# A change to a kernel

A Trainium2 kernel in raw Bass. Each change is traced through the code before it is run; then its result is given, and at the end why.

## The inputs

From the reference program:

~~~python
kernel_name = 'mk_adaln_d1_jaxref_r8_6333e3'
~~~

The reference program's inputs, by name, type and shape:

~~~text
L0_attn_x: float32 [16, 256, 128]
L0_attn_W_in: float32 [128, 512]
L0_attn_conv_w: float32 [256, 4]
L0_attn_conv_b: float32 [256]
L0_attn_W_x: float32 [256, 96]
L0_attn_W_dt: float32 [64, 256]
L0_attn_b_dt: float32 [256]
L0_attn_A_log: float32 [256, 16]
L0_attn_D: float32 [256]
L0_attn_W_out: float32 [256, 128]
L0_ffn_Wq: float32 [16, 64, 128]
L0_ffn_Wk: float32 [16, 64, 128]
L0_ffn_Wv: float32 [8, 64, 128]
L0_ffn_Ws: float32 [16, 8, 128]
L0_ffn_Wd: float32 [16, 8, 128]
L0_ffn_Wo: float32 [8, 128, 64]
L0_c: float32 [16, 128]
L0_wmod: float32 [128, 768]
~~~

## The kernel

This version passes the check below. Parts that the changes do not touch are left out, as marked.

~~~python
from contextlib import ExitStack
import concourse.bass as bass
import numpy as np
from concourse import mybir
F32 = mybir.dt.float32
BF16 = mybir.dt.bfloat16
ALU = mybir.AluOpType
ACT = mybir.ActivationFunctionType
AX = mybir.AxisListType
P = 128
NSEQ, L, DM = 16, 256, 128
DI, NS, NCONV, RK = 256, 16, 4, 64
H, DH, NE = 16, 64, 8
NP = NSEQ // 2
TP = 2 * L
NT = TP // P
HALF = DI // P
SLOTS = 2 * H
NCH = NS
EPS = 1e-5
def constants():
    p = np.arange(P)
    q, low = p // 32, p % 32
    ident = np.eye(P)
    mv = np.stack([(low // 16 == s) & (q == qq) & (low // 8 % 2 == b)
                   for s in range(2) for qq in range(4) for b in range(2)], 1)
    mo = np.stack([(low // 16 == b) & (q == qq) for b in range(2) for qq in range(4)], 1)
    thr = np.broadcast_to(6.0 - np.arange(NE), (P, NE))
    misc = np.broadcast_to([-0.5, 1.0], (P, 2))
    return np.concatenate([ident, mv, mo, thr, misc], 1).astype(np.float32)
class Signal:
    def __init__(self, sem, per):
        self.sem, self.per = sem, per
    def at(self, k, j):
        count = k * self.per + j
        return max(count, 0) if isinstance(count, int) else count
def grow(ap, axis, n):
    ap = ap.unsqueeze(axis)
    shape = list(ap.shape)
    shape[axis] = n
    return ap.to_broadcast(shape)
def build(nc, x, W_in, conv_w, conv_b, W_x, W_dt, b_dt, A_log, D, W_out, Wq, Wk, Wv, Ws, Wd, Wo, c_in, wmod, const, out):
    ctx = ExitStack()
    with ctx:
        def sb(name, shape, dt=F32):
            return ctx.enter_context(nc.sbuf_tensor(name, shape, dt))
        def sig(name, per=1):
            return Signal(ctx.enter_context(nc.semaphore("s_" + name)), per)
        bc_dram = nc.dram_tensor("bc_rows", [NP, 2 * NS, TP], F32).ap()
        x1_dram = nc.dram_tensor("x1_rows", [NP, P, NT, DM], F32).ap()
        gate_dram = nc.dram_tensor("gate_rows", [2, NSEQ, DM], F32).ap()
        cst = sb("cst", [P, P + 16 + 8 + 8 + 2])
        ident = cst[:, 0:128]
        mask_v = cst[:, 128:144]
        mask_o = cst[:, 144:152]
        thr = cst[:, 152:160]
        minus_half = cst[:, 160:161]
        one = cst[:, 161:162]
        w_in = sb("w_in", [P, 2 * DI])
        w_x = sb("w_x", [P, HALF, RK + 2 * NS])
        w_dt = sb("w_dt", [RK, DI])
        w_out = sb("w_out", [P, HALF, DM])
        cw = sb("cw", [P, HALF, NCONV])
        cb = sb("cb", [P, HALF])
        bdt = sb("bdt", [P, HALF])
        a_neg = sb("a_neg", [P, HALF, NS])
        d_skip = sb("d_skip", [P, HALF])
        m_qk = sb("m_qk", [P, H, DM])
        wv_t = sb("wv_t", [P, NE * DH])
        wg_t = sb("wg_t", [P, 2, NE, H])
        wo_t = sb("wo_t", [DH, NE, DM])
        mod_t = sb("mod_t", [P, 4, NSEQ])
        xa = sb("xa", [P, NT, DM])
        xn = sb("xn", [P, NT, DM])
        stat = sb("stat", [P, NT, 6])
        mv1 = sb("mv1", [P, NT, 2])
        ve1 = sb("ve1", [P, NT])
        rs1 = sb("rs1", [P, NT])
        cur1 = sb("cur1", [P, 2, 2])
        hT = sb("hT", [P, TP])
        xcp = sb("xcp", [P, HALF, 2, L + NCONV - 1])
        u = sb("u", [P, TP])
        thr_res = sb("thr_res", [P, TP])
        th_u = sb("th_u", [P, TP])
        sres1 = sb("sres1", [P, HALF, TP])
        sres2 = sb("sres2", [P, HALF, TP])
        xs = sb("xs", [P, HALF, TP])
        xdbl = sb("xdbl", [RK + 2 * NS, TP])
        lz = sb("lz", [P, HALF, TP])
        rz = sb("rz", [P, HALF, TP])
        dt2 = sb("dt2", [P, HALF, TP])
        dtx = sb("dtx", [P, HALF, TP])
        y = sb("y", [P, HALF, TP])
        dA = sb("dA", [P, 2, 2, 2, L])
        bx = sb("bx", [P, 3, 2, TP])
        Bb = sb("Bb", [P, 2, 2, TP])
        Cb = sb("Cb", [P, 2, 2, TP])
        xb = sb("xb", [P, NT, DM])
        ga = sb("ga", [P, 2, DM])
        x1 = sb("x1", [P, NT, DM])
        stat2 = sb("stat2", [P, NT, 6])
        mv2 = sb("mv2", [P, NT, 2])
        ve2 = sb("ve2", [P, NT])
        rs2 = sb("rs2", [P, NT])
        cur2 = sb("cur2", [P, 2, 2])
        hT2n = sb("hT2n", [P, TP])
        gall = rz[:, :, :].rearrange("p a t -> p (a t)").rearrange("p (e v n) -> p e v n", e=NE, v=2)
        thv = lz[:, 0, :].rearrange("p (e n) -> p e n", e=NE)
        mixn = lz[:, 1, :].rearrange("p (t e h) -> p t e h", t=NT, e=NE)
        beats = sb("beats", [P, NE - 1, P], BF16)
        score = sb("score", [P, NE, P], BF16)
        chosen = sb("chosen", [P, NE, 2, NT * H], BF16)
        mixT = sb("mixT", [P, 32, H])
        V2 = sb("V2", [P, 2, 32, DH])
        psb = V2[:, 0, :, :].rearrange("p r d -> p (r d)")
        P2 = sb("P2", [P, 32, DH])
        zT = P2[0:DH, :, :].rearrange("p r d -> p (r d)").rearrange("p (g r) -> p g r", r=32)
        bd = sb("bd", [P, 8, 16, H])
        bdo = bd[:, :, :, :].rearrange("p a c h -> p (a c h)").rearrange("p (r k e) -> p r k e", k=8, e=NE)
        v = sb("v", [P, 2, 32, DH])
        hT2 = sb("hT2", [P, TP])
        chosen_c = sb("chosen_c", [P, NE, NT * H], BF16)
        chosen_t = sb("chosen_t", [P, NE, 2 * H], BF16)
        qs = sb("qs", [P, 2, 2, L])
        nmax = sb("nmax", [P, 2, 2])
        Pm = sb("Pm", [P, 2, 2, L])
        PTs = sb("PTs", [P, 2, 2, L])
        lsum = sb("lsum", [P, 2, 2, H])
        attn = sb("attn", [P, 2, H, DH])
        rl = sb("rl", [P, 2 * H])
        mo = sb("mo", [P, NE, 2 * H])
        moT = sb("moT", [P, 32, NE])
        A2b = sb("A2b", [P, 32, DH])
        xr = sb("xr", [P, 2, DM])
        gb = sb("gb", [P, DM])
        ob = sb("ob", [P, 2, DM])
        wq_stage = V2[0:DH, :, :, :].rearrange("p s r d -> p (s r d)")[:, 0:H * DM].rearrange("p (h c) -> p h c", h=H)
        wk_stage = V2[0:DH, :, :, :].rearrange("p s r d -> p (s r d)")[:, H * DM:2 * H * DM].rearrange("p (h c) -> p h c", h=H)
        vst = v[:, :, :, :].rearrange("p s r d -> p (s r d)")
        wv_stage = vst[:, 0:512].rearrange("p (a c) -> p a c", a=4)
        ws_stage, wd_stage = vst[:, 512:640], vst[:, 640:768]
        wo_stage = vst[:, 768:1280].rearrange("p (e d) -> p e d", e=NE)
        wmod_stage = vst[:, 1280:2048]
        c_stage = vst[0:NSEQ, 2048:2176]
        cT, th_c, silu_c = vst[:, 2176:2192], vst[:, 2192:2208], vst[:, 2208:2224]
        g_raw, g_sign = vst[0:NSEQ, 2304:2560], vst[0:NSEQ, 2560:2816]
        g_abs = vst[0:NSEQ, 3072:3328]
        gate_rows = vst[0:NSEQ, 2816:3072].rearrange("n (g c) -> n g c", g=2)
        SETUP_DVE = 15
        def bank(name):
            return ctx.enter_context(nc.psum_tensor(name, [P, 512], F32))
        Y = [bank("Y0"), bank("Y1")]
        S = [bank("S0"), bank("S1")]
        Q, PT, O, X = bank("Q"), bank("PT"), bank("O"), bank("X")
        w_small = sig("w_small")
        su_pe, su_act, su_dve, su_gate, su_pool = sig("su_pe"), sig("su_act"), sig("su_dve"), sig("su_gate"), sig("su_pool")
        su_th = sig("su_th")
        s_xa, s_cur1, s_st1, s_mv1, s_ve1, s_rs1 = sig("xa", 16), sig("cur1"), sig("st1", 4), sig("mv1", 4), sig("ve1"), sig("rs1")
        s_xn, s_T1, s_hT, s_inp = sig("xn", 4), sig("T1"), sig("hT", 2), sig("inp", 4)
        s_xc, s_thr, s_sres, s_cv, s_thu, s_xs = sig("xc", 2), sig("thr", 2), sig("sres", 2), sig("cv", 8), sig("thu", 2), sig("xs", 2)
        s_xd, s_xds, s_bcw, s_zt, s_az, s_rz, s_ez, s_lz = (sig("xd"), sig("xds"), sig("bcw", 16), sig("zt", 2), sig("az", 2),
                                                           sig("rz", 2), sig("ez"), sig("lz"))
        s_dt, s_dtx, s_y0, s_sr2 = sig("dt"), sig("dtx"), sig("y0", 2), sig("sr2")
        s_bb = [sig("bb0", 64), sig("bb1", 64)]
        s_cb = [sig("cb0", 64), sig("cb1", 64)]
        s_dA, s_bm, s_scan, s_cm, s_ca, s_nr = (sig("dA", NCH), sig("bm", NCH), sig("scan", NCH), sig("cm", NCH), sig("ca", NCH),
                                                sig("nr", NCH))
        s_xb, s_ga, s_y1, s_y2, s_po, s_t1, s_x1, s_x1w = (sig("xb", 16), sig("ga", 16), sig("y1", 2), sig("y2"), sig("po"),
                                                           sig("t1"), sig("x1"), sig("x1w", 16))
        s_cur2, s_st2, s_mv2, s_ve2, s_rs2, s_xn2, s_T2, s_hTn = (sig("cur2"), sig("st2", 4), sig("mv2", 4), sig("ve2"),
                                                                  sig("rs2"), sig("xn2", 4), sig("T2"), sig("hTn", 2))
        s_gt, s_ga_sb, s_thv, s_score, s_chosen, s_sg, s_mix = (sig("gt", 2), sig("gall", 2), sig("thv"), sig("score", 22),
                                                                sig("chosen"), sig("sg"), sig("mix"))
        s_pp, s_ps, s_p2, s_mixT, s_bd, s_vm, s_v2 = (sig("pp", 4), sig("ps", 4), sig("p2"), sig("mixT"), sig("bd", 4),
                                                      sig("vm", 8), sig("v2", 8))
        s_v, s_hT2, s_cht, s_chc = sig("v", 2), sig("hT2"), sig("cht"), sig("chc")
        s_q, s_qs, s_sc, s_mx, s_ex, s_tp, s_pt, s_pv, s_oa = (sig("q", SLOTS // 2), sig("qs", SLOTS // 2), sig("sc", SLOTS), sig("mx", SLOTS),
                                                               sig("ex", SLOTS), sig("tp", SLOTS), sig("pt", SLOTS),
                                                               sig("pv", SLOTS), sig("oa", 8))
        s_xr, s_gb, s_rl, s_mo, s_moT, s_A2, s_bdo, s_z, s_zs, s_res, s_o1, s_ob, s_out = (
            sig("xr", 32), sig("gb", 32), sig("rl", 2), sig("mo", 2), sig("moT", 2), sig("A2", 2), sig("bdo", 2), sig("z", 8),
            sig("zs", 8), sig("res", 2), sig("o1", 2), sig("ob", 2), sig("out", 32))
        x_pairs = x.rearrange("(k s) (b t) c -> k t (s b) c", s=2, b=2)
        out_seqs = out.rearrange("n (b t) c -> n t b c", b=2)
        ENGINES = ("sync", "tensor", "scalar", "vector", "gpsimd")
        PLAN = {e: [] for e in ENGINES}
        def plan(time, *steps, **at):
            for step in steps:
                for e in ENGINES:
                    PLAN[e].append((at.get(e, time), step))
        plan(0.5, ("M2", "gate"))
        plan(1.0, ("M1", "start"))
        plan(1.5, ("M2", "project"))
        plan(2.5, ("M2", "residual"))
        plan(3.5, ("M2", "scale"))
        plan(1.5, ("A2b", "attn", 1))
        plan(2.0, ("A2b", "turn", 1))
        plan(4.5, ("M2", "transpose"), scalar=5.0)
        plan(4.5, ("A2b", "spread", 1))
        for j in range(4):
            plan(6.5 + j, ("A2b", "z", 1, j), scalar=7.0 + j)
        plan(5.5, ("A0", "gates", 0), scalar=6.0)
        plan(6.0, ("A0", "gates", 1), scalar=6.5)
        plan(10.5, ("A2b", "out", 1))
        for d in range(1, NE):
            plan(6.5 + d / 2, ("A0", "rank", d))
        plan(10.5, ("A0", "top2"), scalar=7.0)
        for j in range(4):
            plan(7.0 + j, ("A0", "values", j), scalar=7.5 + j)
        plan(11.5, ("A0", "turn"))
        plan(12.0, ("A0", "spread", 0))
        for rc in range(4):
            t = 13.0 + 2 * rc
            plan(t, ("A0", "mix", rc, 0), scalar=t + 0.5)
            plan(t + 1, ("A0", "mix", rc, 1), scalar=t + 1.5)
            if rc < 3:
                plan(t + 1, ("A0", "spread", rc + 1))
        plan(16.0, ("M0", "norm"))
        plan(17.0, ("M0", "scale"))
        plan(18.5, ("M0", "transpose"), scalar=19.0)
        plan(18.0, ("A2a", "attn", 0))
        plan(18.5, ("A2a", "turn", 0))
        plan(20.5, ("A2a", "spread", 0))
        for j in range(4):
            plan(22.5 + j, ("A2a", "z", 0, j), scalar=23.0 + j)
            plan(21.0 + j, ("M0", "project", j), vector=21.0 + j)
        plan(27.0, ("A2a", "out", 0), vector=27.5)
        plan(24.0, ("M0", "conv", 0), vector=23.5)
        plan(24.5, ("M0", "silu", 0))
        plan(26.0, ("M0", "conv", 1), vector=25.5)
        plan(26.5, ("M0", "silu", 1))
        plan(27.5, ("M0", "xdbl"))
        plan(28.5, ("M0", "dt", 0))
        plan(29.5, ("M0", "dt", 1))
        plan(30.5, ("M0", "log"))
        for c in range(NCH):
            t = 2.5 + (13 * c) // 8
            plan(t, ("M1", "chunk", c), vector=t + 1)
            plan(t + 2, ("M1", "times_c", c))
            plan(t + 4 if c < NCH - 1 else 31.0, ("M1", "sum", c))
        for e in ENGINES:
            PLAN[e].sort(key=lambda entry: entry[0])
        def steps(engine, time):
            return [step for t, step in PLAN[engine] if t == time]
        LAG = {"M0": 1, "M1": 0, "M2": -1, "A0": -1, "A1": -2, "A2a": -2, "A2b": -3}
        FIRST, LAST = -1, NP + 2
        LOOP_FROM, LOOP_TO = 3, NP - 1
        def is_pair(k):
            return not isinstance(k, int) or 0 <= k < NP
        def has(stage, b):
            return is_pair(b + LAG[stage])
        def run(eng, body):
            for b in range(FIRST, LOOP_FROM):
                body(b)
            with eng.Fori(LOOP_FROM, LOOP_TO) as b:
                body(b)
            for b in range(LOOP_TO, LAST + 1):
                body(b)
        block = ctx.enter_context(nc.Block())
        @block.sync
        def _(sp):
            loads = [(cst[:, :], const), (w_in[:, :], W_in), (w_x[:, :, :], W_x.rearrange("(a p) n -> p a n", p=P)),
                     (w_dt[:, :], W_dt), (w_out[:, :, :], W_out.rearrange("(a p) n -> p a n", p=P)),
                     (cw[:, :, :], conv_w.rearrange("(a p) n -> p a n", p=P)),
                     (cb[:, :], conv_b.rearrange("(a p) -> p a", p=P)), (bdt[:, :], b_dt.rearrange("(a p) -> p a", p=P)),
                     (a_neg[:, :, :], A_log.rearrange("(a p) n -> p a n", p=P)),
                     (d_skip[:, :], D.rearrange("(a p) -> p a", p=P)),
                     (c_stage, c_in), (wmod_stage, wmod),
                     (wq_stage, Wq.rearrange("h d c -> d h c")), (wk_stage, Wk.rearrange("h d c -> d h c")),
                     (wv_stage, Wv.rearrange("(a e) d c -> (e d) a c", e=2)),
                     (ws_stage, Ws.rearrange("h e c -> (h e) c")), (wd_stage, Wd.rearrange("h e c -> (h e) c")),
                     (wo_stage, Wo.rearrange("e f d -> f e d"))]
            with nc.allow_non_contiguous_dma(reason="three vectors of 256 values, channels on partitions"):
                for dst, src in loads:
                    sp.dma_start(dst, src).then_inc(w_small.sem, 16)
            sp.wait_ge(su_gate.sem, su_gate.at(0, 1))
            sp.dma_start(gate_dram.rearrange("g n c -> n g c"), gate_rows).then_inc(su_pool.sem, 16)
            def step(k, stage, name, *a):
                if (stage, name) == ("M0", "norm"):
                    sp.wait_ge(s_xn.sem, s_xn.at(k, 0))
                    sp.dma_start(xa[:, :, :], x_pairs[k]).then_inc(s_xa.sem, 16)
                elif (stage, name) == ("M0", "xdbl"):
                    sp.wait_ge(s_xds.sem, s_xds.at(k, 1))
                    sp.dma_start(bc_dram[k], xdbl[RK:RK + 2 * NS, :]).then_inc(s_bcw.sem, 16)
                elif (stage, name) == ("M1", "chunk"):
                    if a[0] % 2 == 0:
                        g = a[0] // 2
                        rows = bc_dram[k, 2 * g:2 * g + 2, :]
                        if g == 0:
                            sp.wait_ge(s_dtx.sem, s_dtx.at(k, 1))
                        else:
                            sp.wait_ge(s_bm.sem, s_bm.at(k, 2 * (g - 1)))
                        sp.dma_start(Bb[:, g % 2], grow(rows, 0, P)).then_inc(s_bb[g % 2].sem, 16)
                        rows = bc_dram[k, NS + 2 * g:NS + 2 * g + 2, :]
                        sp.wait_ge(s_cm.sem, s_cm.at(k, 2 * (g - 1)))
                        sp.dma_start(Cb[:, g % 2], grow(rows, 0, P)).then_inc(s_cb[g % 2].sem, 16)
                elif (stage, name) == ("M2", "gate"):
                    if isinstance(k, int) and k == 0:
                        sp.wait_ge(su_pool.sem, su_pool.at(0, 16))
                    sp.wait_ge(s_x1w.sem, s_x1w.at(k, 0))
                    sp.dma_start(xb[:, :, :], x_pairs[k]).then_inc(s_xb.sem, 16)
                    sp.wait_ge(s_t1.sem, s_t1.at(k, 0))
                    sp.dma_start(ga[:, :, :], grow(gate_pairs[k], 0, P)).then_inc(s_ga.sem, 16)
                elif (stage, name) == ("M2", "residual"):
                    sp.wait_ge(s_x1.sem, s_x1.at(k, 1))
                    sp.dma_start(x1_dram[k], x1[:, :, :]).then_inc(s_x1w.sem, 16)
                elif name == "attn":
                    s = a[0]
                    if isinstance(k, int):
                        sp.wait_ge(s_x1w.sem, s_x1w.at(k, 16))
                    sp.wait_ge(s_ob.sem, s_ob.at(k, s))
                    sp.dma_start(xr[:, :, :], x1_dram[k, :, 2 * s:2 * s + 2, :]).then_inc(s_xr.sem, 16)
                    sp.wait_ge(s_o1.sem, s_o1.at(k, s))
                    sp.dma_start(gb[:, :], grow(gate_seqs[2 * k + s], 0, P)).then_inc(s_gb.sem, 16)
                elif name == "out":
                    s = a[0]
                    sp.wait_ge(s_ob.sem, s_ob.at(k, s + 1))
                    sp.dma_start(out_seqs[2 * k + s], ob[:, :, :]).then_inc(s_out.sem, 16)
            gate_pairs = gate_dram[0].rearrange("(k s) c -> k s c", s=2)
            gate_seqs = gate_dram[1]
            def body(b):
                for i in range(2 * SLOTS):
                    for stage, *a in steps("sync", i / 2):
                        if has(stage, b):
                            step(b + LAG[stage], stage, *a)
            run(sp, body)
            sp.wait_ge(s_out.sem, s_out.at(NP, 0))
        @block.tensor
        def _(pe):
            pe.wait_ge(w_small.sem, w_small.at(0, 16 * 18))
            nc.tensor.transpose(X[:, 0:NSEQ], c_stage, ident[0:NSEQ, 0:NSEQ]).then_inc(su_pe.sem, 1)
            pe.wait_ge(su_act.sem, su_act.at(0, 1))
            for i in range(4):
                last = nc.tensor.transpose(X[:, i * P:(i + 1) * P], wv_stage[:, i, :], ident)
            last.then_inc(su_pe.sem, 1)
            pe.wait_ge(su_act.sem, su_act.at(0, 2))
            nc.tensor.transpose(X[:, 0:P], ws_stage, ident)
            nc.tensor.transpose(X[:, P:2 * P], wd_stage, ident).then_inc(su_pe.sem, 1)
            for i in range(2):
                pe.wait_ge(su_act.sem, su_act.at(0, 3 + i))
                for j in range(4):
                    last = nc.tensor.transpose(X[0:DH, j * P:(j + 1) * P], wo_stage[:, 4 * i + j, :], ident)
                last.then_inc(su_pe.sem, 1)
            for i in range(4):
                pe.wait_ge(su_act.sem, su_act.at(0, 5 + i))
                for j in range(4):
                    last = nc.tensor.matmul(X[:, j * P:(j + 1) * P], wq_stage[:, 4 * i + j, :], wk_stage[:, 4 * i + j, :],
                                            start=True, stop=True)
                last.then_inc(su_pe.sem, 1)
            pe.wait_ge(su_dve.sem, su_dve.at(0, 1))
            pe.wait_ge(su_act.sem, su_act.at(0, 9))
            for i, part in enumerate((0, 1, 3, 4)):
                last = nc.tensor.matmul(X[:, i * NSEQ:(i + 1) * NSEQ], wmod_stage[:, part * DM:(part + 1) * DM], silu_c,
                                        start=True, stop=True)
            last.then_inc(su_pe.sem, 1)
            pe.wait_ge(su_act.sem, su_act.at(0, 10))
            for i, part in enumerate((2, 5)):
                last = nc.tensor.matmul(X[0:NSEQ, i * DM:(i + 1) * DM], silu_c, wmod_stage[:, part * DM:(part + 1) * DM],
                                        start=True, stop=True)
            last.then_inc(su_pe.sem, 1)
            pe.wait_ge(su_dve.sem, su_dve.at(0, SETUP_DVE))
            freed = [None]
            def fill(b, frees, lag, j):
                if freed[0] is not None:
                    s, lag0, j0 = freed[0]
                    pe.wait_ge(s.sem, s.at(b + lag0, j0))
                freed[0] = (frees, lag, j)
            def step(b, stage, name, *a):
                lag = LAG[stage]
                k = b + lag
                if (stage, name) == ("M0", "transpose"):
                    fill(b, s_hT, lag, 2)
                    pe.wait_ge(s_xn.sem, s_xn.at(k, 4))
                    for t in range(NT):
                        last = nc.tensor.transpose(X[:, t * P:(t + 1) * P], xn[:, t, :], ident)
                    last.then_inc(s_T1.sem, 1)
                elif (stage, name) == ("M0", "project"):
                    m = a[0]
                    fill(b, (s_xc if m < 2 else s_sres), lag, m % 2 + 1)
                    pe.wait_ge(s_hT.sem, s_hT.at(k, 2))
                    nc.tensor.matmul(X[:, :], w_in[:, m * P:(m + 1) * P], hT[:, :], start=True, stop=True).then_inc(s_inp.sem, 1)
                elif (stage, name) == ("M0", "xdbl"):
                    fill(b, s_xds, lag, 1)
                    pe.wait_ge(s_xs.sem, s_xs.at(k, 2))
                    for m in range(HALF):
                        last = nc.tensor.matmul(X[0:RK + 2 * NS, :], w_x[:, m, :], xs[:, m, :], start=(m == 0), stop=(m == 1))
                    last.then_inc(s_xd.sem, 1)
                elif (stage, name) == ("M0", "dt"):
                    m = a[0]
                    fill(b, s_rz, lag, m + 1)
                    pe.wait_ge(s_xds.sem, s_xds.at(k, 1))
                    nc.tensor.matmul(X[:, :], w_dt[:, m * P:(m + 1) * P], xdbl[0:RK, :], start=True, stop=True).then_inc(s_zt.sem, 1)
                elif (stage, name) == ("M1", "sum"):
                    c = a[0]
                    m = c % 2
                    if c < 2:
                        pe.wait_ge(s_y1.sem, s_y1.at(k, m - 1))
                    pe.wait_ge(s_ca.sem, s_ca.at(k, c + 1))
                    nc.tensor.matmul(Y[m][:, :], ident, bx[:, c % 3, 0, :], start=(c < 2), stop=(c >= NCH - 2)).then_inc(s_nr.sem, 1)
                elif (stage, name) == ("M2", "project"):
                    fill(b, s_t1, lag, 1)
                    pe.wait_ge(s_y2.sem, s_y2.at(k, 1))
                    for t in range(NT):
                        for m in range(HALF):
                            last = nc.tensor.matmul(X[:, t * P:(t + 1) * P], y[:, m, t * P:(t + 1) * P], w_out[:, m, :],
                                                    start=(m == 0), stop=(m == 1))
                    last.then_inc(s_po.sem, 1)
                elif (stage, name) == ("M2", "transpose"):
                    fill(b, s_hTn, lag, 2)
                    pe.wait_ge(s_xn2.sem, s_xn2.at(k, 4))
                    for t in range(NT):
                        last = nc.tensor.transpose(X[:, t * P:(t + 1) * P], xn[:, t, :], ident)
                    last.then_inc(s_T2.sem, 1)
                elif name == "gates":
                    fill(b, s_ga_sb, lag, a[0] + 1)
                    pe.wait_ge(s_hTn.sem, s_hTn.at(k, 2))
                    for j in range(2):
                        t = 2 * a[0] + j
                        last = nc.tensor.matmul(X[:, j * 256:(j + 1) * 256], hT2n[:, t * P:(t + 1) * P],
                                                wg_t[:, :, :, :].rearrange("p v e h -> p (v e h)"), start=True, stop=True)
                    last.then_inc(s_gt.sem, 1)
                elif name == "values":
                    t = a[0]
                    fill(b, s_ps, lag, t + 1)
                    nc.tensor.matmul(X[:, :], hT2n[:, t * P:(t + 1) * P], wv_t[:, :], start=True, stop=True).then_inc(s_pp.sem, 1)
                elif name == "mix":
                    rc, s = a
                    fill(b, s_v2, lag, 2 * rc + s + 1)
                    pe.wait_ge(s_p2.sem, s_p2.at(k, 1))
                    pe.wait_ge(s_bd.sem, s_bd.at(k, rc + 1))
                    for r in range(8):
                        last = nc.tensor.matmul(X[:, r * DH:(r + 1) * DH],
                                                bd[:, r, 8 * s:8 * s + 8, :].rearrange("p a h -> p (a h)"),
                                                P2[:, 8 * rc + r, :], start=True, stop=True)
                    last.then_inc(s_vm.sem, 1)
                elif name == "z":
                    s, j = a
                    fill(b, s_zs, lag, 4 * s + j + 1)
                    pe.wait_ge(s_A2.sem, s_A2.at(k, s + 1))
# ... lines 440 to 454 left out
            def project_q(k, n):
                s, h = divmod(2 * n, H)
                if n == 0:
                    pe.wait_ge(s_hT2.sem, s_hT2.at(k, 1))
                pe.wait_ge(s_qs.sem, s_qs.at(k, n))
                for j in range(2):
                    last = nc.tensor.matmul(Q[:, j * L:(j + 1) * L], m_qk[:, h + j, :], hT2[:, s * L:(s + 1) * L],
                                            start=True, stop=True)
                last.then_inc(s_q.sem, 1)
            def scores(k, i):
                s = i // H
                pe.wait_ge(s_qs.sem, s_qs.at(k, i // 2 + 1))
                pe.wait_ge(s_ex.sem, s_ex.at(k, i - 1))
                for it in range(2):
                    last = nc.tensor.matmul(S[i % 2][:, it * L:(it + 1) * L], qs[:, i // 2 % 2, i % 2, it * P:(it + 1) * P],
                                            hT2[:, s * L:(s + 1) * L], start=True, stop=True)
                last.then_inc(s_sc.sem, 1)
            def turn_probs(k, i):
                pe.wait_ge(s_ex.sem, s_ex.at(k, i + 1))
                pe.wait_ge(s_pt.sem, s_pt.at(k, i))
                for jt in range(2):
                    for it in range(2):
                        last = nc.tensor.transpose(PT[:, jt * L + it * P:jt * L + (it + 1) * P],
                                                   Pm[:, i % 2, it, jt * P:(jt + 1) * P], ident)
                last.then_inc(s_tp.sem, 1)
# ... lines 480 to 524 left out
        def _(act):
# ... lines 526 to 550 left out
            def step(k, stage, name, *a):
# ... lines 552 to 558 left out
                elif (stage, name) == ("M0", "project"):
# ... lines 560 to 565 left out
                    else:
                        act.wait_ge(s_sres.sem, s_sres.at(k, m - 2))
                        nc.scalar.activation(thr_res[:, :], X[:, :], ACT.Tanh, scale=0.5).then_inc(s_thr.sem, 1)
                elif (stage, name) == ("M0", "conv"):
                    m = a[0]
                    act.wait_ge(s_cv.sem, s_cv.at(k, 4 * m + 4))
# ... lines 572 to 578 left out
                elif (stage, name) == ("M0", "dt"):
# ... lines 580 to 585 left out
                    nc.scalar.activation(lz[:, m, :], X[:, :], ACT.Abs, bias=bdt[:, m:m + 1]).then_inc(s_az.sem, 1)
                elif (stage, name) == ("M0", "log"):
                    act.wait_ge(s_az.sem, s_az.at(k, 2))
                    flat = lz[:, :, :].rearrange("p a t -> p (a t)")
                    nc.scalar.activation(flat, flat, ACT.Exp, scale=-1.0).then_inc(s_ez.sem, 1)
                    act.wait_ge(s_ez.sem, s_ez.at(k, 1))
                    nc.scalar.activation(flat, flat, ACT.Ln, bias=one).then_inc(s_lz.sem, 1)
                elif (stage, name) == ("M1", "chunk"):
                    c = a[0]
                    g, m = divmod(c, 2)
# ... lines 596 to 626 left out
                elif name == "values":
# ... lines 628 to 633 left out
                    nc.scalar.activation(psb[:, t * 512:(t + 1) * 512], X[:, :], ACT.Copy).then_inc(s_ps.sem, 1)
                elif name == "mix":
                    rc, s = a
                    act.wait_ge(s_vm.sem, s_vm.at(k, 2 * rc + s + 1))
                    act.wait_ge(s_p2.sem, s_p2.at(k, 1))
                    if (rc, s) == (0, 1):
                        if is_pair(k - 1):
                            act.wait_ge(s_v.sem, s_v.at(k - 1, 2))
                    nc.scalar.activation(V2[:, s, 8 * rc:8 * rc + 8, :], X[:, :].rearrange("p (r d) -> p r d", r=8), ACT.Copy)\
                        .then_inc(s_v2.sem, 1)
                elif name == "z":
# ... lines 645 to 652 left out
            def exps(k, i):
                s, h = divmod(i, H)
                act.wait_ge(s_mx.sem, s_mx.at(k, i + 1))
                act.wait_ge(s_tp.sem, s_tp.at(k, i - 1))
                if h == 0:
                    if is_pair(k - 1):
                        act.wait_ge(s_rl.sem, s_rl.at(k - 1, s + 1))
                for it in range(2):
                    last = nc.scalar.activation(Pm[:, i % 2, it, :], S[i % 2][:, it * L:(it + 1) * L], ACT.Exp,
                                                bias=nmax[:, i % 2, it:it + 1], accum_out=lsum[:, s, it, h:h + 1])
                last.then_inc(s_ex.sem, 1)
            def copy_probs(k, i):
                act.wait_ge(s_tp.sem, s_tp.at(k, i + 1))
                act.wait_ge(s_pv.sem, s_pv.at(k, i - 1))
                nc.scalar.activation(PTs[:, i % 2, :, :].rearrange("p j i -> p (j i)"), PT[:, :], ACT.Copy).then_inc(s_pt.sem, 1)
            def copy_attn(k, n):
                s, part = divmod(n, 4)
                act.wait_ge(s_pv.sem, s_pv.at(k, 4 * n + 4))
                if part == 0:
                    act.wait_ge(s_A2.sem, s_A2.at(k, s))
                nc.scalar.activation(attn[:, :, 4 * part:4 * part + 4, :],
                                     O[:, :].rearrange("p (h b d) -> p b h d", h=4, b=2), ACT.Copy).then_inc(s_oa.sem, 1)
            def hand_over(k):
                act.wait_ge(s_chosen.sem, s_chosen.at(k, 1))
                if is_pair(k - 1):
                    act.wait_ge(s_mo.sem, s_mo.at(k - 1, 1))
                    nc.scalar.activation(chosen_t[:, :, :], chosen_c[:, :, 2 * H:4 * H], ACT.Copy).then_inc(s_cht.sem, 1)
                    act.wait_ge(s_cht.sem, s_cht.at(k - 1, 1))
                nc.scalar.activation(chosen_c[:, :, :], chosen[:, :, 1, :], ACT.Copy).then_inc(s_chc.sem, 1)
# ... lines 682 to 704 left out
        def _(dve):
            dve.wait_ge(w_small.sem, w_small.at(0, 16 * 18))
            n = [0]
            def setup(ins):
                ins.then_inc(su_dve.sem, 1)
                n[0] += 1
                return n[0]
# ... lines 712 to 733 left out
            def token_stats(k, src, st, mv, ve, cur, part, s_st, s_mv, s_ve, s_cur, s_hn):
                for t in range(NT):
                    nc.vector.bn_stats(st[:, t, :], src[:, t, :]).then_inc(s_st.sem, 1)
                dve.wait_ge(s_st.sem, s_st.at(k, 4))
                dve.wait_ge(s_hn.sem, s_hn.at(k, 0))
                nc.vector.tensor_copy(cur[:, :, :], mod_t[:, part:part + 2, bass.ds(2 * k, 2)]).then_inc(s_cur.sem, 1)
                for t in range(NT):
                    nc.vector.bn_aggr(mv[:, t, :], st[:, t, :]).then_inc(s_mv.sem, 1)
                dve.wait_ge(s_mv.sem, s_mv.at(k, 4))
                nc.vector.tensor_scalar(ve[:, :], mv[:, :, 1], EPS, None, ALU.add).then_inc(s_ve.sem, 1)
            def normalise(k, src, mv, rs, part, s_rs, s_dst, s_turned):
                dve.wait_ge(s_rs.sem, s_rs.at(k, 1))
                if part == 0:
                    if is_pair(k - 2):
                        dve.wait_ge(s_T2.sem, s_T2.at(k - 2, 1))
                elif is_pair(k + 1):
                    dve.wait_ge(s_T1.sem, s_T1.at(k + 1, 1))
                dve.wait_ge(s_turned.sem, s_turned.at(k, 0))
                for t in range(NT):
                    nc.vector.tensor_scalar(xn[:, t, :], src[:, t, :], mv[:, t, 0:1], rs[:, t:t + 1], ALU.subtract, ALU.mult)\
                        .then_inc(s_dst.sem, 1)
            def step(k, stage, name, *a):
# ... lines 756 to 760 left out
                elif (stage, name) == ("M0", "project"):
                    m = a[0] - 2
                    if m >= 0:
                        dve.wait_ge(s_thr.sem, s_thr.at(k, m + 1))
                        dve.wait_ge(s_sr2.sem, s_sr2.at(k, 0))
                        nc.vector.scalar_tensor_tensor(out=sres1[:, m, :], in0=thr_res[:, :], scalar=1.0, in1=X[:, :],
                                                       op0=ALU.add, op1=ALU.mult).then_inc(s_sres.sem, 1)
                elif (stage, name) == ("M0", "conv"):
                    m = a[0]
                    dve.wait_ge(s_xc.sem, s_xc.at(k, m + 1))
# ... lines 771 to 774 left out
                    for j in range(1, NCONV):
                        dve.wait_ge(s_cv.sem, s_cv.at(k, 4 * m + j))
                        nc.vector.scalar_tensor_tensor(out=u3, in0=xcp[:, m, :, j:j + L], scalar=cw[:, m, j:j + 1], in1=u3,
                                                       op0=ALU.mult, op1=ALU.add).then_inc(s_cv.sem, 1)
                elif (stage, name) == ("M0", "silu"):
                    m = a[0]
                    dve.wait_ge(s_thu.sem, s_thu.at(k, m + 1))
# ... lines 782 to 786 left out
                elif (stage, name) == ("M0", "dt"):
                    m = a[0]
                    dve.wait_ge(s_az.sem, s_az.at(k, m + 1))
                    nc.vector.tensor_scalar(rz[:, m, :], X[:, :], bdt[:, m:m + 1], 0.0, ALU.add, ALU.max).then_inc(s_rz.sem, 1)
                elif (stage, name) == ("M1", "start"):
                    dve.wait_ge(s_lz.sem, s_lz.at(k, 1))
                    dve.wait_ge(s_rz.sem, s_rz.at(k, 2))
# ... lines 794 to 802 left out
                    nc.vector.tensor_copy(sres2[:, :, :], sres1[:, :, :]).then_inc(s_sr2.sem, 1)
                elif (stage, name) == ("M1", "chunk"):
                    c = a[0]
                    dve.wait_ge(s_dA.sem, s_dA.at(k, c + 1))
# ... lines 807 to 848 left out
                elif name == "top2":
# ... lines 850 to 858 left out
                    nc.vector.tensor_tensor(mixn.rearrange("p t e h -> p e t h"),
                                            thv.rearrange("p e (t h) -> p e t h", t=NT),
                                            chosen[:, :, 0, :].rearrange("p e (t h) -> p e t h", t=NT), ALU.mult)\
                        .then_inc(s_mix.sem, 1)
                elif (stage, name) == ("A0", "turn"):
                    dve.wait_ge(s_ps.sem, s_ps.at(k, 4))
                    dve.wait_ge(s_vm.sem, s_vm.at(k, 0))
# ... lines 866 to 904 left out
            def hand_over(k):
                dve.wait_ge(s_hTn.sem, s_hTn.at(k, 2))
                dve.wait_ge(s_sc.sem, s_sc.at(k, 0))
                nc.vector.tensor_copy(hT2[:, :], hT2n[:, :]).then_inc(s_hT2.sem, 1)
            def turn_values(k, s):
                dve.wait_ge(s_v2.sem, s_v2.at(k, 8))
                dve.wait_ge(s_pv.sem, s_pv.at(k, 0))
                nc.vector.transpose(v[:, s, :, :].rearrange("p g d -> p d g"),
                                    V2[:, s, :, :].rearrange("p r d -> p d r")).then_inc(s_v.sem, 1)
            def copy_q(k, n):
                dve.wait_ge(s_q.sem, s_q.at(k, n + 1))
                dve.wait_ge(s_sc.sem, s_sc.at(k, 2 * n - 2))
                nc.vector.tensor_copy(qs[:, n % 2, :, :].rearrange("p j t -> p (j t)"), Q[:, :]).then_inc(s_qs.sem, 1)
            def row_max(k, i):
                dve.wait_ge(s_sc.sem, s_sc.at(k, i + 1))
                dve.wait_ge(s_ex.sem, s_ex.at(k, i - 1))
                nc.vector.tensor_reduce(nmax[:, i % 2, :], S[i % 2][:, :].rearrange("p (i j) -> p i j", i=2), AX.X, ALU.max,
                                        negate=True).then_inc(s_mx.sem, 1)
# ... lines 923 to 950 left out
        def _(pool):
            pool.wait_ge(su_dve.sem, su_dve.at(0, SETUP_DVE))
            def step(k, stage, name, *a):
                if (stage, name) in (("M0", "norm"), ("M2", "residual")):
# ... lines 955 to 957 left out
                    nc.gpsimd.tensor_tensor(rs[:, :], ve[:, :], minus_half.to_broadcast([P, NT]), ALU.pow).then_inc(s_rs.sem, 1)
                elif (stage, name) == ("M1", "chunk"):
                    c = a[0]
                    g, m = divmod(c, 2)
# ... lines 962 to 965 left out
                    nc.gpsimd.tensor_tensor(bx[:, c % 3], grow(dtx[:, m, :], 1, 2), Bb[:, g % 2], ALU.mult).then_inc(s_bm.sem, 1)
                elif (stage, name) == ("A0", "spread"):
                    rc = a[0]
                    pool.wait_ge(s_mixT.sem, s_mixT.at(k, 1))
                    pool.wait_ge(s_vm.sem, s_vm.at(k, 2 * rc))
                    if rc == 0:
                        if is_pair(k - 2):
                            pool.wait_ge(s_z.sem, s_z.at(k - 2, 8))
                    nc.gpsimd.tensor_tensor(bd[:, :, :, :], grow(mixT[:, 8 * rc:8 * rc + 8, :], 2, 16),
                                            grow(grow(mask_v, 1, 8), 3, H), ALU.mult).then_inc(s_bd.sem, 1)
                elif name == "spread":
                    s = a[0]
                    pool.wait_ge(s_z.sem, s_z.at(k, 4 * s))
# ... lines 979 to 982 left out
                    nc.gpsimd.tensor_tensor(bdo[:, :, :, :], grow(moT[:, :, :], 2, 8), grow(grow(mask_o, 1, 32), 3, NE),
                                            ALU.mult).then_inc(s_bdo.sem, 1)
                elif (stage, name) == ("M1", "times_c"):
                    c = a[0]
                    g = c // 2
# ... lines 988 to 992 left out
            def body(b):
                for i in range(2 * SLOTS):
                    for stage, *a in steps("gpsimd", i / 2):
                        if has(stage, b):
                            step(b + LAG[stage], stage, *a)
            run(pool, body)
_INS = ["L0_attn_x", "L0_attn_W_in", "L0_attn_conv_w", "L0_attn_conv_b", "L0_attn_W_x", "L0_attn_W_dt", "L0_attn_b_dt",
        "L0_attn_A_log", "L0_attn_D", "L0_attn_W_out", "L0_ffn_Wq", "L0_ffn_Wk", "L0_ffn_Wv", "L0_ffn_Ws", "L0_ffn_Wd",
        "L0_ffn_Wo", "L0_c", "L0_wmod"]
def kernel(**inputs):
# ... lines 1003 to 1006 left out
    for name in _INS:
        a = np.ascontiguousarray(inputs[name])
        arrays[f"in_{name}"] = a
        args.append(nc.dram_tensor(f"in_{name}", a.shape, mybir.dt.from_np(a.dtype), kind="ExternalInput").ap())
    shape_only = constants()
    arrays["in_constants"] = shape_only
    args.append(nc.dram_tensor("in_constants", shape_only.shape, F32, kind="ExternalInput").ap())
    out = nc.dram_tensor("out_x", (NSEQ, L, DM), F32, kind="ExternalOutput").ap()
# ... lines 1015 to 1018 left out
~~~

## The check

Each version is built for the chip and then run in the instruction-level simulator with its race detector on. The run must end, and the outputs must be finite and agree with the reference within bounds. A version can fail by a data race, a semaphore race, a deadlock, NaN or inf, wrong values, a read of memory that it has not written, or a refusal by the build. The simulator fills memory that was never written with NaN and refuses most reads of bytes that still belong to an earlier tile.

## Change 1, to the kernel above

~~~diff
--- before.py
+++ after.py
@@ -211,10 +211,10 @@
         plan(12.0, ("A0", "spread", 0))
         for rc in range(4):
             t = 13.0 + 2 * rc
-            plan(t, ("A0", "mix", rc, 0), scalar=t + 0.5)
-            plan(t + 1, ("A0", "mix", rc, 1), scalar=t + 1.5)
+            plan(t, ("A0", "mix", rc, 0))
+            plan(t + 0.5, ("A0", "mix", rc, 1), scalar=t + 1)
             if rc < 3:
-                plan(t + 1, ("A0", "spread", rc + 1))
+                plan(t + 0.5, ("A0", "spread", rc + 1))
         plan(16.0, ("M0", "norm"))
         plan(17.0, ("M0", "scale"))
         plan(18.5, ("M0", "transpose"), scalar=19.0)
@@ -235,7 +235,7 @@
         plan(30.5, ("M0", "log"))
         for c in range(NCH):
             t = 2.5 + (13 * c) // 8
-            plan(t, ("M1", "chunk", c), vector=t + 1)
+            plan(t, ("M1", "chunk", c), scalar=t - 1, vector=t + 1)
             plan(t + 2, ("M1", "times_c", c))
             plan(t + 4 if c < NCH - 1 else 31.0, ("M1", "sum", c))
         for e in ENGINES:
~~~

### Trace

1. The diff, hunk by hunk.
 - Hunk 1, mix loop: ("A0","mix",rc,0) moves on scalar from t+0.5 to t. ("A0","mix",rc,1) moves from t+1 to t+0.5 (scalar t+1.5 to t+1). ("A0","spread",rc+1) moves from t+1 to t+0.5. Touched: PSUM bank X, V2, bd, s_vm, s_v2, s_bd.
 - Hunk 2: ("M1","chunk",c) on scalar moves from t to t-1. Touched: dA and s_dA.
 - No instruction, shape or operand changes; only per-engine order does.

2. Numbers for the mix loop, t = 13, 15, 17, 19.
 - tensor: (0,0) 13, (0,1) 13.5, (1,0) 15, (1,1) 15.5, (2,0) 17, (2,1) 17.5, (3,0) 19, (3,1) 19.5.
 - scalar: 13, 14, 15, 16, 17, 18, 19, 20.
 - gpsimd spread(1..3): 13.5, 15.5, 17.5.

3. Does the earlier spread overwrite bd too soon? Pool runs `pool.wait_ge(s_vm.sem, s_vm.at(k, 2 * rc))`: spread(1) needs vm 2, that is mix(0,0) and mix(0,1), on tensor at 13 and 13.5. Neither needs the new bd, since mix(0,·) waits `s_bd.at(k, rc + 1)` = 1, given by spread(0) at 12. Mix(1,0) needs bd 2, from spread(1) at 13.5, before tensor's 15. Closed for bytes and for order.

4. Is V2 or X exposed by the tighter pace? Scalar still waits `s_vm.at(k, 2 * rc + s + 1)` before reading X, and tensor's next fill waits on s_v2. The guard `s_v.at(k - 1, 2)` stays at (0,1), now at scalar 14; as printed, it does not cover the (0,0) write of V2[:,0], whose ordering comes through p2 and s_ps. No access loses a wait.

5. Who else fills X between 13 and 20? `plan(18.5, ("M0", "transpose"), scalar=19.0)` does. On tensor the X order is mix(2,1) 17.5, M0 transpose 18.5, mix(3,0) 19, mix(3,1) 19.5. Project 0 follows at 21.

6. What does tensor wait for at mix(3,0)? The transpose called `fill(b, s_hT, lag, 2)`, so `freed[0]` is (s_hT, 1, 2). The next fill, in mix(3,0), emits `pe.wait_ge(s.sem, s.at(b + lag0, j0))`, which is s_hT.at(b+1, 2) = 2(b+1)+2. Only then are its eight matmuls issued, and the last one increments s_vm.

7. What is the scalar order at 19? Two entries now have time 19.0: mix(3,0) and M0 transpose. `PLAN[e].sort(key=lambda entry: entry[0])` uses the time alone, and Python's sort is stable, so insertion order decides. The `for rc in range(4)` loop runs before `plan(18.5, ("M0", "transpose"), scalar=19.0)`. Hence scalar issues mix(3,0) first and M0 transpose second. Previously mix(3,0) was at 19.5, after the transpose.

8. Does that close a cycle? Scalar's mix(3,0) begins with `act.wait_ge(s_vm.sem, s_vm.at(k, 2 * rc + s + 1))`, that is s_vm at k*8+7, which only tensor's mix(3,0) supplies. Tensor's mix(3,0) waits for s_hT to be complete for pair b+1. The scalar lines of M0 transpose, which would increment s_hT, are left out. The printed evidence that they are scalar's is the separate scalar time 19.0, half a slot after tensor's 18.5, the same lag as every scalar evacuation of X. Then scalar waits on tensor and tensor waits on a scalar instruction queued behind the wait. The Trainium skill states that ScalarE is strict FIFO, so nothing overtakes it.

9. When is it first met? LAG gives M0 pair b+1 and A0 pair b-1. At b = -1 and 0, A0 has no pair, so transpose runs alone. At b = 1, M0 has pair 2 and A0 pair 0: tensor needs s_hT = 2*2+2 = 6 while it stands at 4; scalar needs s_vm = 7 while it stands at 6. Both stop, in the unrolled part, before the Fori.

10. Is the earlier transpose at 18.5 itself satisfied? It waits s_v2 from mix(2,1), scalar 18, fine. So the first stop is at 19.

11. Hunk 2: chunk 0 on scalar at 1.5, chunk 15 (t = 26.5) at 25.5. dA has two slots; chunk c reuses the slot of c-2, whose vector step is at t(c-2)+1. With t(c)-t(c-2) of 3 or 4, scalar at t(c)-1 is still later. The scalar lines for the chunk are left out; the order alone shows no cycle, and a wait in them moves with the write.

12. Weighing: the bytes stay ordered, but the tie at scalar 19.0 inverts the X evacuation order against tensor's fill order. The stall is certain on every schedule from b = 1 if scalar owns s_hT, as the plan indicates. The forecast is a deadlock.

Verdict before the run: it deadlocks (chance of passing: 4 in 100).

### Result

The version deadlocked.

~~~text
DeadlockException: Deadlock detected!
simulate(): machine quiescent with 7 timeline(s) still parked — deadlock:
  Core 0: PE waits for ACT, ACT waits for PE.
  The program has branches, so an instruction said to be still to come may never run.
  Core 0: PE is stuck at I-774 (EventSemaphore, just before kernel.py:432): s_hT (Sem115) is 4 and must be >= 6. ACT I-5267 (Activation, kernel.py:557) would add 1, but comes 3 instructions after I-5262, where ACT is stuck; 5 more instructions would add to it.
  Core 0: ACT is stuck at I-5262 (EventSemaphore, just before kernel.py:642): s_vm (Sem173) is 6 and must be >= 7. PE I-782 (Matmult, kernel.py:432) would add 1, but comes 8 instructions after I-774, where PE is stuck; 33 more instructions would add to it.
  Core 0: DVE is stuck at I-7653 (TensorScalarPtr, kernel.py:809): s_bm (Sem140) is 27 and must be >= 28. PL I-9825 (TensorTensor, kernel.py:966) would add 1, but PL is stuck at it; 52 more instructions would add to it.
  Core 0: SP is stuck at I-150 (DMACopy, kernel.py:293): s_bm (Sem140) is 27 and must be >= 28. PL I-9825 (TensorTensor, kernel.py:966) would add 1, but PL is stuck at it; 52 more instructions would add to it.
  Core 0: PL is stuck at I-9825 (TensorTensor, kernel.py:966): s_nr (Sem144) is 24 and must be >= 25. PE I-795 (Matmult, kernel.py:399) would add 1, but comes 18 instructions after I-774, where PE is stuck; 55 more instructions would add to it.
~~~

## Trying a fix

Steps 6 to 8 already found this fault. PE at I-774 has s_hT 4 and needs 6; ACT at I-5262 has s_vm 6 and needs 7. The stable sort at scalar 19.0 is the fault, so the M0 transpose must be inserted before the mix loop.

~~~diff
--- before.py
+++ after.py
@@ -210,4 +210,5 @@
         plan(11.5, ("A0", "turn"))
         plan(12.0, ("A0", "spread", 0))
+        plan(18.5, ("M0", "transpose"), scalar=19.0)
         for rc in range(4):
             t = 13.0 + 2 * rc
@@ -218,5 +219,4 @@
         plan(16.0, ("M0", "norm"))
         plan(17.0, ("M0", "scale"))
-        plan(18.5, ("M0", "transpose"), scalar=19.0)
         plan(18.0, ("A2a", "attn", 0))
         plan(18.5, ("A2a", "turn", 0))
~~~

At scalar 19.0 the transpose evacuation now comes before mix(3,0), matching the order in which tensor fills X. All times of the change stay, and no other tie is affected by the moved line. Tensor and scalar now wait on each other in turn within slot 19. The remaining risk is attention work in left-out lines, which the stopped run at b = 1 had not yet combined with the tighter mix times or the earlier chunks. Chance of passing: 82 in 100.

The patched version passed the check.

The run confirms that the swapped insertion order cures the fault; it adds no wait and keeps every time of the change, so it gives up no part of it. Both hunks passed together, and neither is proven alone; the patched version was not run on a chip. In the try, "must be inserted before the mix loop" is too strong: `scalar=18.5` for the transpose, untested, would also break the tie.

## Why change 1 failed

The code's rule decides: each `fill` waits until X has been emptied of its previous use. ACT empties X for both the M0 transpose and mix(3,0), so it has to do so in the order in which PE fills X. Before the change, `scalar=t + 0.5` kept mix(3,0) half a slot behind the transpose. A chip would hang too: the Trainium skill says ScalarE is strict FIFO and TensorE keeps matmuls in program order, moving only weight loads ahead.

The trace in hindsight. One phrase proves false on recount: step 8's "the same lag as every scalar evacuation of X". `plan(28.5, ("M0", "dt", 0))` and `plan(21.0 + j, ("M0", "project", j), vector=21.0 + j)` give scalar the same time as tensor, and ACT reads X in both steps. The conclusion of step 8 does not depend on it. Steps 6, 7 and 8 decided the case, and step 9 placed the stop at the right b.

Step 8 inferred from the plan, with the scalar lines left out, that ACT increments s_hT; the message confirms it. Step 4's "comes through p2 and s_ps" leans partly on left-out lines. Step 11 also left the scalar chunk lines unseen; its slot gaps of 3 or 4 recount correctly. The patched version keeps hunk 2 and passes, so the earlier chunks hold beside the new mix times, but no run tested them by themselves.

To carry over. When per-engine times of steps sharing one PSUM bank are moved, list the bank's fill order on TensorE beside the emptying order on each engine that empties it, resolving equal times by the sort's insertion order; an inversion on one engine deadlocks if each fill waits for the previous emptying and each emptying waits for its own fill.
